# A change to a kernel

A Trainium2 kernel in raw Bass. Each change is traced through the code before it is run; then its result is given, and at the end why.

## The inputs

The reference program's inputs, by name, type and shape:

~~~text
x: float32 [16, 128, 512]
ctx_1024: float32 [16, 128, 256]
fside_BxSx2_0: float32 [16, 128, 2]
L0_xattn_Wq: float32 [512, 512]
L0_xattn_Wkv: float32 [256, 1024]
L0_xattn_Wout: float32 [512, 512]
L0_xattn_bout: float32 [512]
L0_ffn_gate_w: float32 [16, 512]
L0_ffn_bias: float32 [16]
L0_ffn_shared_w1: float32 [352, 512]
L0_ffn_shared_w3: float32 [352, 512]
L0_ffn_shared_w2: float32 [512, 352]
L0_ffn_w1: float32 [16, 352, 512]
L0_ffn_w3: float32 [16, 352, 512]
L0_ffn_w2: float32 [16, 512, 352]
~~~

## The kernel

This version passes the check below. Parts that the changes do not touch are left out, as marked.

~~~python
from contextlib import ExitStack
from math import pi
import concourse.bass as bass
from concourse import mybir
F32 = mybir.dt.float32
F16 = mybir.dt.float16
U32 = mybir.dt.uint32
I32 = mybir.dt.int32
ACT = mybir.ActivationFunctionType
ALU = mybir.AluOpType
AX_X = mybir.AxisListType.X
P = 128
B = 16
DIM, CTX_DIM = 512, 256
KC, KCC = DIM // P, CTX_DIM // P
HEADS, HD = 32, 16
PAIRS = HEADS // 2
STACK = 4 * HD
CH = 4
# ... lines 20 to 23 left out
SUB = 2
COUNTED, TABLED = 6, 12
ROT = HD // 2
E, TOPK = 16, 2
INNER = 352
W13 = 2 * INNER
ICH = [(0, P), (P, P), (2 * P, INNER - 2 * P)]
T = B * P
GROUPS = B * TOPK
LEAST = (T * TOPK) // (SUB * P)
TILES = LEAST + E - 1
SUBS = SUB * TILES
SHARED = B // SUB
EPS = 1e-5
# ... lines 38 to 55 left out
def build(nc, x, ctxT, pos, wq, wkv, wo, bout, gateT, gbias, s13, s2, e13, e2, out):
    with ExitStack() as stack:
        def sb(name, shape, dt=F32):
            return stack.enter_context(nc.sbuf_tensor(name, shape, dt))
        def ps(name, shape, dt=F32):
            return stack.enter_context(nc.psum_tensor(name, shape, dt))
        def sem(name):
            return stack.enter_context(nc.semaphore(name))
        xn2_dram = nc.dram_tensor("xn2_dram", [T, 2 * DIM], F16, kind="Internal").ap()
        xn2T_dram = nc.dram_tensor("xn2T_dram", [T, 2 * DIM], F16, kind="Internal").ap()
        sums_dram = nc.dram_tensor("sums_dram", [HEADS, P], F32, kind="Internal").ap()
        stream = sb("stream", [P, B, DIM])
        used_twice = sb("used_twice", [P, 18 * DIM])
        wq16 = used_twice[:, 0:4 * DIM].bitcast(F16).rearrange("p (a c n) -> p a c n", a=2, c=KC)
        wkv16 = used_twice[:, 4 * DIM:8 * DIM].bitcast(F16).rearrange("p (a c n) -> p a c n", a=2, c=KCC)
# ... lines 71 to 74 left out
        gate16 = sb("gate16", [P, 2, KC, E], F16)
        gbias_sb = sb("gbias_sb", [P, E])
        pos_sb = sb("pos_sb", [P, B, 2])
        ident = sb("ident", [P, P])
        ident16 = sb("ident16", [P, P], F16)
        before = sb("before", [P, P], F16)
        ones16 = sb("ones16", [P, P], F16)
        carrier_dve, carrier_pool = sb("carrier_dve", [P, 1]), sb("carrier_pool", [P, 2 * SUB + 1])
        minus_half = sb("minus_half", [P, 1])
        angle = sb("angle", [P, B, ROT])
        turns = sb("turns", [P, B, ROT])
        cos_t = sb("cos_t", [P, B, HD])
        sin_t = sb("sin_t", [P, B, HD])
        ctx_sb = sb("ctx_sb", [P, 2, KCC, P])
        ctx16 = sb("ctx16", [P, 2, 2, KCC, P], F16)
        stats1, mv1, rstd1 = sb("stats1", [P, 6]), sb("mv1", [P, 2]), sb("rstd1", [P, 1])
        stats2, mv2, rstd2 = sb("stats2", [P, 6]), sb("mv2", [P, 2]), sb("rstd2", [P, 1])
        xn = sb("xn", [P, DIM])
        xnT = sb("xnT", [P, 2, KC, P], F16)
        rot = sb("rot", [P, 2 * DIM])
        swp = sb("swp", [P, 2 * DIM])
# ... lines 96 to 98 left out
        vpad = used_twice_too[:, 0:4 * DIM].rearrange("p (b h d) -> p b h d", b=2, h=HEADS)
        spread16 = sb("spread16", [2 * HEADS, CH, P], F16)
# ... lines 101 to 105 left out
        sums = sb("sums", [HEADS, P])
        recip = sb("recip", [HEADS, P])
        recip16 = sb("recip16", [2 * HEADS, P], F16)
        attn = sb("attn", [P, CH, P])
        attnT = sb("attnT", [P, 2, KC, P], F16)
        xn2 = sb("xn2", [P, 2, DIM])
# ... lines 112 to 142 left out
        in_sub = swp[:].bitcast(F16)[:, 0:GROUPS * SUBS].rearrange("p (g t) -> p g t", t=SUBS)
# ... lines 144 to 153 left out
        w13 = sb("w13", [P, 2, KC, W13])
        w2 = sb("w2", [P, 2, len(ICH), DIM])
        wq_in = w13[:, 0].rearrange("p c n -> p (c n)")[:, 0:KC * DIM].rearrange("p (c n) -> p c n", c=KC)
        wkv_in = w13[:, 1].rearrange("p c n -> p (c n)")[:, 0:KCC * 2 * DIM].rearrange("p (c n) -> p c n", c=KCC)
        wo_in = w2[:].rearrange("p b c n -> p (b c n)")[:, 0:KC * DIM].rearrange("p (c n) -> p c n", c=KC)
        from_at = sb("from_at", [P, 2, SUB], U32)
        to_at = sb("to_at", [P, 2, SUB], U32)
        W2N = len(ICH) * DIM
        each = 2 * (KC * W13 + W2N) // 2
        def split_in(words):
            at = words.bitcast(F16)
            return (at[:, 0:2 * KC * W13].rearrange("p (a c n) -> p a c n", a=2, c=KC),
                    at[:, 2 * KC * W13:].rearrange("p (a c n) -> p a c n", a=2, c=len(ICH)))
# ... lines 167 to 170 left out
        act_g = sb("act_g", [P, INNER])
        hidden = sb("hidden", [P, len(ICH) * P])
        hiddenT = sb("hiddenT", [P, 2, len(ICH), P], F16)
# ... lines 174 to 181 left out
        p_g, p_u, p_hT = p_qk[:, 0:INNER], p_sc[3][:, 0:INNER], p_pv[:, 0:len(ICH) * P]
        p_y = p_sc
        p_rank = p_sc[2][:].rearrange("p (g e) -> p g e", e=E)
        p_total = p_v[:, 0:E]
        p_table = p_v[:, 0:2 * SUBS]
        w_o = sem("w_o"); w_hi = sem("w_hi"); w_lo = sem("w_lo"); ctx_hi = sem("ctx_hi"); ctx_lo = sem("ctx_lo"); w_q = sem("w_q"); w_kv = sem("w_kv"); w_late = sem("w_late"); w_shared = sem("w_shared")
        x_early = sem("x_early"); x_next = sem("x_next"); x_late = sem("x_late"); pos_loaded = sem("pos_loaded")
# ... lines 189 to 195 stand in the diff
        q_rot, k_rot = sem("q_rot"), sem("k_rot")
        q_hi, k_hi = sem("q_hi"), sem("k_hi")
        q_parts, k_parts = sem("q_parts"), sem("k_parts")
# ... lines 199 to 204 left out
        pv_done = sem("pv_done"); weighed_kept = sem("weighed_kept"); recip_step = sem("recip_step")
# ... lines 206 to 208 left out
        wo_done = sem("wo_done"); ln2_step = sem("ln2_step"); rstd2_ready = sem("rstd2_ready")
# ... lines 210 to 223 left out
        x_t = x.rearrange("b p d -> p b d")
        block = stack.enter_context(nc.Block())
        by_pair = vpad.rearrange("p b (m a) d -> p b m (a d)", a=2)
        v_part = bass.AP(by_pair.tensor, by_pair.offset, [by_pair.ap[0], [HEADS * 2 * HD, 2], [4 * HD, PAIRS], [2 * HD + 1, 2], [2, HD]])
        ones_part = bass.AP(by_pair.tensor, by_pair.offset + 1, [by_pair.ap[0], [4 * HD, 2 * PAIRS], [2 * HD - 1, 2], [2, HD]])
        q_part = parts[:, 0:HEADS].rearrange("p h (t u d) -> p h t u d", t=2, u=2)
        k_part = parts[:, HEADS:2 * HEADS]
        k_hi_part = bass.AP(k_part.tensor, k_part.offset, [k_part.ap[0], k_part.ap[1], [3 * HD, 2], [1, HD]])
        k_lo_part = k_part[:, :, HD:3 * HD].rearrange("p h (t d) -> p h t d", t=2)
        def twice_each(rows):
            return rows.rearrange("p (h o d) -> p h o d", o=1, d=HD).broadcast_to([P, HEADS, 2, HD])
# ... lines 235 to 238 left out
        def later(b, n):
            return not isinstance(b, int) or b >= n
        def pipeline(body, eng, first, last, loop_from, loops, ahead=()):
            def step(b, par):
                def on(d, part, *args):
                    if isinstance(b, int) and b + d == 0 and part in ahead:
                        return
                    if not isinstance(b, int) or 0 <= b + d < B:
                        part(b + d, (par + d) % 2, *args)
                body(b, on)
            for b in range(first, loop_from):
                step(b, b % 2)
            with eng.Fori(0, loops) as r:
                for u in range(2):
                    step(r * 2 + (loop_from + u), (loop_from + u) % 2)
            for b in range(loop_from + 2 * loops, last + 1):
                step(b, b % 2)
# ... lines 256 to 258 left out
        def pairs(body, eng, ahead=None, halves=False):
# ... lines 260 to 295 left out
        def _(sp):
            sp.nop().then_inc(xn2_stored, 16)
            sp.dma_start(stream[:, 0:1, :], x_t[:, 0:1, :]).then_inc(x_early, 16)
            sp.dma_start(wkv_in, wkv.rearrange("(c p) n -> p c n", p=P)).then_inc(w_kv, 16)
            sp.dma_start(ctx_sb[:, 0], ctxT[0].rearrange("(c p) t -> p c t", p=P)).then_inc(ctx_loaded, 16)
            sp.dma_start(wq_in, wq.rearrange("(c p) n -> p c n", p=P)).then_inc(w_q, 16)
            sp.wait_ge(ctx_loaded, 16)
            sp.wait_ge(x_early, 16)
            sp.dma_start(ctx_sb[:, 1], ctxT[1].rearrange("(c p) t -> p c t", p=P)).then_inc(ctx_loaded, 16)
            sp.dma_start(stream[:, 1:2, :], x_t[:, 1:2, :]).then_inc(x_early, 16)
            sp.dma_start(stream[:, 2:4, :], x_t[:, 2:4, :]).then_inc(x_next, 16)
# ... lines 307 to 318 left out
            def load_ctx(b, half):
# ... lines 320 to 322 left out
                sp.dma_start(ctx_sb[:, half], ctxT[bass.ds(b, 1)].rearrange("o (c p) t -> p (o c) t", p=P)).then_inc(ctx_loaded, 16)
            def turn_parts(b, par, to, ready, parts_ready, at, half):
                sp.wait_ge(parts_ready, b + 1)
                if later(b, 1):
                    sp.wait_ge(shifted, b * (NCH // 2) - (2 - 2 * half))
                sp.nop().then_inc(turning, 1)
                heads = slice(at + HALF * half, at + HALF * (half + 1))
                sp.dma_start_transpose(to[:, 8 * half:8 * half + 8, :], parts[:, heads, :].rearrange("p h k -> p (h k)")).then_inc(ready[half], 16)
# ... lines 331 to 344 left out
            def load_sums(b, par):
                sp.wait_ge(sums_stored, b * 32 + 32)
                sp.nop().then_inc(turning, 1)
                if later(b, 1):
                    sp.wait_ge(recip_step, b * 3 - 2)
# ... lines 350 to 354 left out
            def step(b, on):
# ... lines 356 to 365 left out
                if isinstance(b, int) and b == B - 1:
                    sp.wait_ge(xn2T_stored, 2 * 16)
                    sp.dma_start(out[T:T + P], stream[:, 0, :]).then_inc(out_stored, 16)
                    for n in range(2):
                        sp.dma_start(xeT[:, n].rearrange("p a c t -> p (a c t)"), xn2T_dram[n * P:(n + 1) * P]).then_inc(sems.xT_loaded[n], 16)
            pipeline(step, sp, 1, B + 5, 8, (B - 2 - 8) // 2)
# ... lines 372 to 375 left out
            def load_weights(j, par, kept):
# ... lines 377 to 379 left out
                sp.dma_start(w13[:, par], e13[bass.ds(e, 1)].rearrange("o (c p) n -> p (o c) n", p=P), **new).then_inc(w13_loaded[par], 16)
                sp.wait_ge(lo2, done * len(ICH))
                sp.dma_start(w2[:, par, 0:2, :], e2[bass.ds(e, 1), 0:2 * P].rearrange("o (c p) n -> p (o c) n", p=P), **new).then_inc(w2_loaded[par], 16)
                sp.dma_start(w2[0:ICH[2][1], par, 2, :], e2[bass.ds(e, 1), 2 * P:INNER].rearrange("o p n -> (o p) n"), **new).then_inc(w2_loaded[par], 16)
# ... lines 384 to 387 left out
            def ahead(j, par, kinds):
                if kinds[0] == "routed" and kinds[2]:
                    load_weights(j + 2, par, True)
            def pair(j, par, kinds):
                if kinds[0] == "shared":
# ... lines 393 to 395 left out
                    for u in range(SUB):
                        n = j * SUB + u
# ... lines 398 to 400 left out
                        sp.dma_start(out[n * P:(n + 1) * P], stream[:, n, :]).then_inc(out_stored, 16)
            pairs(pair, sp, ahead=ahead)
            sp.wait_ge(out_stored, (B + 1) * 16)
# ... lines 404 to 410 stand in the diff
                    pe.wait_ge(negT_ready, b - 1)
                for c in range(KC):
                    mm = pe.transpose(p_tr[:, c, :], xn[:, c * P:(c + 1) * P], ident[:])
                mm.then_inc(xnT_done, 1)
            PARTS = [(0, 0), (0, 1), (1, 0)]
            def product(to, rows, w, c, last):
                for r_part, w_part in PARTS:
                    mm = pe.matmul(to, rows[:, r_part, c, :], w[:, w_part, c, :],
                                   start=(c == 0 and r_part + w_part == 0), stop=(c == last and r_part == 1))
                return mm
            def project_q(b, par, c):
                if c == 0:
                    pe.wait_ge(xnT_lo, b + 1)
                    pe.wait_ge(turned_k, b * 3 + 3)
                    if not later(b, 1):
                        pe.wait_ge(w_lo, KCC + KC)
                mm = product(p_qk[:], xnT, wq16, c, KC - 1)
                if c == KC - 1:
                    mm.then_inc(q_done, 1)
            def project_k(b, par, c):
                if c == 0:
                    pe.wait_ge(ctx_lo, b + 1)
                    if later(b, 1):
                        pe.wait_ge(turned_q, b * 3)
                    else:
                        pe.wait_ge(w_lo, KCC)
                mm = product(p_qk[:], ctx16[:, par], wkv16[:, :, :, 0:DIM], c, KCC - 1)
                if c == KCC - 1:
                    mm.then_inc(k_done, 1)
            def project_v(b, par, c):
                if c == 0:
                    pe.wait_ge(ctx_lo, b + 1)
# ... lines 443 to 449 stand in the diff
            def scores(b, par, cc):
                if cc % 2 == 0:
                    pe.wait_ge(qT_ready[cc // 2], b * 16 + 16)
# ... lines 453 to 455 left out
                elif later(b, 1):
                    pe.wait_ge(exp_ready, b * NCH + (2 * cc - 2))
                for n in range(CH):
                    for a in range(2):
                        rows = slice(a * STACK, (a + 1) * STACK)
                        mm = pe.matmul(p_scored(2 * cc + a)[:, n * P:(n + 1) * P], qT[rows, CH * cc + n, :], kT[rows, CH * cc + n, :], start=True, stop=True)
# ... lines 462 to 469 left out
            def shifted_scores(b, par, cc):
                if cc == 0:
                    pe.wait_ge(negT_ready, b + 1)
                elif cc >= 2:
                    pe.wait_ge(exp_ready, b * NCH + (2 * cc - 2))
                for n in range(CH):
                    for a in range(2):
                        rows = slice(a * STACK, (a + 1) * STACK)
                        pe.matmul(p_scored(2 * cc + a)[:, n * P:(n + 1) * P], kT[rows, CH * cc + n, :], qT[rows, CH * cc + n, :], start=True, stop=False)
                    for a in range(2):
                        rows, at = slice(a * STACK, (a + 1) * STACK), a * STACK + CH * cc + n
                        mm = pe.matmul(p_scored(2 * cc + a)[:, n * P:(n + 1) * P], ident16[rows, at:at + 1].broadcast_to([STACK, P]), negmaxT[rows, :], start=False, stop=True)
                mm.then_inc(shifted, 1)
            def weigh_values(b, par, i):
# ... lines 484 to 490 left out
                for c in (2 * i, 2 * i + 1):
                    at = c % 2 * 2 * P + i % 2 * P
                    for n in range(CH):
                        mm = pe.matmul(p_pv[2 * HD * n:2 * HD * (n + 1), at:at + P], vpad[:, par, head(c, n), :], prob[:, c % RING, n * P:(n + 1) * P],
                                       start=(c % 4 == 0), stop=(c % 4 == 3), skip_group_check=True)
                mm.then_inc(pv_done, 1)
            def spread_recip(b, par):
                if not later(b, 1):
                    pe.wait_ge(consts, 1)
                pe.wait_ge(recip_step, b * 3 + 3)
                for i in range(CH):
                    mm = pe.matmul(p_pv[:, i * P:(i + 1) * P], spread16[:, i, :], recip16[:], start=(i == 0), stop=(i == CH - 1), skip_group_check=True)
                mm.then_inc(spread_done, 1)
            def project_out(b, par, c):
                if c == 0:
                    pe.wait_ge(attnT_lo, b + 1)
                    if not later(b, 1):
                        pe.wait_ge(w_lo, KCC + 2 * KC)
# ... lines 509 to 515 stand in the diff
            def xn2_transpose(b, par):
                pe.wait_ge(xn2_lo, b + 1)
                last_xn, last_neg = (min(b + 6, B), min(b + 4, B)) if isinstance(b, int) else (b + 6, b + 4)
                pe.wait_ge(xnT_lo, last_xn)
# ... lines 520 to 535 left out
            def step(b, on):
                on(0, project_k, 0)
                on(-2, negmax_transpose)
                on(0, project_k, 1)
                on(-2, shifted_scores, 0)
                on(-2, shifted_scores, 1)
# ... lines 542 to 557 stand in the diff
                    pe.wait_ge(lo13, KC)
                    gate(0, 0, 0, 0, "shared")
                on(-1, scores, 1)
                on(0, project_q, 2)
                on(0, project_q, 3)
# ... lines 563 to 569 left out
                if isinstance(b, int) and b == B + 1:
# ... lines 571 to 578 left out
            def rows_by(w, p_out, at, u):
                for c in range(KC):
                    for x_part, w_part in PARTS:
                        mm = pe.matmul(p_out, xeT[:, u, x_part, c, :], w[:, w_part, c, at:at + INNER],
# ... lines 583 to 591 left out
            def up(n, u, j, par, kind):
                rows_by(split["shared" if kind == "shared" else par][0], p_u, INNER, u).then_inc(sems.u_done, 1)
            def hidden_transpose(n):
                pe.wait_ge(sems.hidden_ready, n + 1)
                for c in range(len(ICH)):
                    mm = pe.transpose(p_hT[:, c * P:(c + 1) * P], hidden[:, c * P:(c + 1) * P], ident[:])
                mm.then_inc(sems.hT_done, 1)
            def down(n, u, j, par, kind):
# ... lines 600 to 603 left out
                if kind == "routed":
                    pe.wait_ge(lo2, split_no(j) * len(ICH))
# ... lines 606 to 628 left out
            def pair(j, par, kinds):
                for u in range(SUB):
# ... lines 631 to 645 left out
                    if first:
# ... lines 647 to 649 left out
                        pe.wait_ge(lo2, len(ICH))
# ... lines 651 to 658 left out
            pipeline(step, pe, 0, B + 1, 8, (B - 8) // 2, ahead=[xn_transpose])
# ... lines 660 to 663 left out
        def _(act):
# ... lines 665 to 674 left out
            def q_high(b, par):
                act.wait_ge(q_rot, b + 1)
# ... lines 677 to 679 left out
                act.copy(q_part[:, :, :, 0, :], twice_each(rot[:, 0:DIM])).then_inc(q_hi, 1)
            def k_high(b, par):
# ... lines 682 to 685 left out
                act.copy(k_hi_part, twice_each(rot[:, DIM:2 * DIM])).then_inc(k_hi, 1)
# ... lines 687 to 691 left out
            def weighed_copy(b, par, half):
                act.wait_ge(pv_done, b * 4 + (2 * half + 2))
# ... lines 694 to 696 left out
                act.copy(weighed[:, :, half], p_pv[:].rearrange("p (e n) -> p e n", e=2)).then_inc(weighed_kept, 1)
# ... lines 698 to 702 left out
            def xn2T_copy(b, par):
                act.wait_ge(xn2T_done, b + 1)
                if later(b, 1):
                    act.wait_ge(gate_done, b)
# ... lines 707 to 713 stand in the diff
                    act.wait_ge(xn2T_done, b - 1)
                act.copy(xn2_parts[:, par, 0], xn2[:, par]).then_inc(xn2_hi, 1)
            def ctx_high(b, par):
# ... lines 717 to 720 left out
                act.copy(ctx16[:, par, 0], ctx_sb[:, par]).then_inc(ctx_hi, 1)
            def weights_high(to, rows, chunks, loaded):
                act.wait_ge(loaded, 16)
# ... lines 724 to 730 stand in the diff
                for c in range(KC):
                    act.activation(split["shared"][0][:, 0, c], w13[:, 0, c], ACT.Copy, scale=W_SCALE).then_inc(hi13, 1)
            def split_shared2():
                act.wait_ge(qT_ready[0], B * 16)
                for c, (i, k) in enumerate(ICH):
                    act.activation(split["shared"][1][0:k, 0, c], w2[0:k, 0, c], ACT.Copy, scale=W_SCALE).then_inc(hi2, 1)
# ... lines 737 to 739 left out
            act.dma_start(pos_sb[:], pos).then_inc(pos_loaded, 16)
            weights_high(wkv16, wkv_in, KCC, w_kv)
            ctx_high(0, 0)
            xnT_copy(0, 0)
            act.wait_ge(trig, 4)
# ... lines 745 to 751 stand in the diff
                on(-3, exp, 1)
                on(-3, exp, 2)
                on(-1, xnT_copy)
# ... lines 755 to 765 left out
                if isinstance(b, int) and b == B + 2:
                    gate_act(0)
                on(-6, xn2T_copy)
                if isinstance(b, int) and b == B + 1:
                    split_shared13()
# ... lines 771 to 781 stand in the diff
                    act.activation(gate16[:, 0], gate_sb[:], ACT.Copy, scale=W_SCALE).then_inc(gate_parts, 1)
                if isinstance(b, int) and b == B + 2:
                    split_shared2()
# ... lines 785 to 793 left out
            pipeline(step, act, 0, B + 2, 8, (B - 8) // 2, ahead=[ctx_high, xnT_copy])
# ... lines 795 to 806 left out
            def w13_high(j, par, c):
                if c == 0:
                    if isinstance(j, int) and j == SHARED:
                        act.wait_ge(table_made, 1)
                    act.wait_ge(w13_loaded[par], (j - SHARED - par) * 8 + 16)
                    act.wait_ge(sems.u_done, (j - 1) * SUB)
                act.activation(split[par][0][:, 0, c], w13[:, par, c], ACT.Copy, scale=W_SCALE).then_inc(hi13, 1)
            def w2_high(j, par, c):
                if c == 0:
                    act.wait_ge(w2_loaded[par], (j - SHARED - par) * 16 + 32)
                    act.wait_ge(sems.y_done, (j - 1) * SUB)
                k = ICH[c][1]
                act.activation(split[par][1][0:k, 0, c], w2[0:k, par, c], ACT.Copy, scale=W_SCALE).then_inc(hi2, 1)
# ... lines 820 to 822 left out
            def pair(j, par, kinds):
                n = j * SUB
                split_next = kinds[1] == "routed"
                first, second = (kinds[0] == "shared" and j == at for at in range(2))
# ... lines 827 to 865 left out
        def _(dve):
            def ln(step, per, at, b, rows, stats, mv, rstd_ready, rstd, to, part):
                base = b * per + at
                if part == "stats":
                    dve.bn_stats(stats[:], rows).then_inc(step, 1)
# ... lines 871 to 878 stand in the diff
            def row(b):
                return stream[:, bass.ds(b, 1), :].rearrange("p o d -> p (o d)")
            def ln1_stats(b, par):
                if not later(b, 2):
# ... lines 883 to 903 stand in the diff
            def weights_low(to, rows, chunks, before_them):
                for c in chunks:
                    dve.wait_ge(w_hi, before_them + c + 1)
                    dve.scalar_tensor_tensor(to[:, 1, c], rows[:, c], W_SCALE, to[:, 0, c], ALU.mult, ALU.subtract).then_inc(w_lo, 1)
            def residual(b, par):
                dve.wait_ge(wo_done, b + 1)
                dve.wait_ge(bias_added, b + 1)
                dve.scalar_tensor_tensor(row(b), p_v[:], 1 / W_SCALE, row(b), ALU.mult, ALU.add).then_inc(ln2_step, 1)
            def turn(rows, at, b, done, turned, kept):
# ... lines 913 to 915 left out
                cos_b = cos_t[:, bass.ds(b, 1), :].broadcast_to([P, HEADS, HD])
                dve.tensor_tensor(rot[:, at:at + DIM].rearrange("p (h d) -> p h d", d=HD), rows.rearrange("p (h d) -> p h d", d=HD), cos_b, ALU.mult).then_inc(turned, 1)
                r4 = rows.rearrange("p (h r two) -> p h r two", two=2, r=ROT)
                s4 = swp[:, at:at + DIM].rearrange("p (h r two) -> p h r two", two=2, r=ROT)
                t4 = sin_t[:, bass.ds(b, 1), :].rearrange("p o (r two) -> p o r two", two=2)
                for side in range(2):
                    dve.tensor_tensor(s4[:, :, :, side], r4[:, :, :, 1 - side], t4[:, :, :, side].broadcast_to([P, HEADS, ROT]), ALU.mult).then_inc(turned, 1)
            def q_turn(b, par):
# ... lines 924 to 929 stand in the diff
                    dve.wait_ge(negT_done, b)
                at = CH * (c // 2)
                dve.tensor_reduce(negmax[:, c % 2, at:at + CH], p_scored(c)[:].rearrange("p (h t) -> p h t", t=P),
# ... lines 933 to 938 left out
            def sums_invert(b, par):
                dve.wait_ge(sums_loaded, b * 16 + 16)
                dve.reciprocal(recip[:], sums[:]).then_inc(recip_step, 1)
# ... lines 942 to 948 stand in the diff
                dve.wait_ge(values_moved, b * 32 + 32)
                dve.wait_ge(spread_done, b + 1)
                if later(b, 1):
                    dve.wait_ge(attnT_lo, b)
                dve.tensor_tensor(attn[:], p_pv[:].rearrange("p (c t) -> p c t", t=P), values[:], ALU.mult).then_inc(attn_ready, 1)
            def w2_low(to, par, c):
                k = ICH[c][1]
                dve.scalar_tensor_tensor(to[1][0:k, 1, c], w2[0:k, par, c], W_SCALE, to[1][0:k, 0, c],
                                         ALU.mult, ALU.subtract).then_inc(lo2, 1)
            def w13_low(to, par, c):
# ... lines 959 to 965 stand in the diff
            def split_shared2():
                for c in range(len(ICH)):
                    dve.wait_ge(hi2, c + 1)
# ... lines 969 to 972 left out
            dve.wait_ge(x_early, 16)
            ln1_stats(0, 0)
            ln1_norm(0, 0)
            dve.wait_ge(pos_loaded, 16)
            half = ROT // 2
            for p in range(2):
                for i in range(half):
                    last = dve.tensor_scalar(angle[:, :, p * half + i], pos_sb[:, :, p], 10000.0 ** (-i / half), None, ALU.mult)
            last.then_inc(trig, 1)
            dve.wait_ge(trig, 1)
            dve.tensor_scalar(turns[:], angle[:], 1 / (2 * pi), ROUND, ALU.mult, ALU.add).then_inc(trig, 1)
            dve.wait_ge(trig, 2)
            dve.tensor_scalar(turns[:], turns[:], -ROUND, -2 * pi, ALU.add, ALU.mult).then_inc(trig, 1)
            dve.wait_ge(trig, 3)
            dve.tensor_tensor(turns[:], turns[:], angle[:], ALU.add).then_inc(rot_setup, 1)
# ... lines 988 to 990 left out
            dve.scalar_tensor_tensor(turns[:], angle[:], -1.0, angle[:], ALU.mult, ALU.min).then_inc(rot_setup, 1)
            dve.wait_ge(rot_setup, 3)
            dve.tensor_scalar(turns[:], turns[:], pi / 2, None, ALU.add).then_inc(trig, 1)
            weights_low(wkv16, wkv_in, range(KCC), 0)
# ... lines 995 to 998 left out
            dve.tensor_scalar(cos_p[:, :, :, 1], cos_p[:, :, :, 0], 1 / W_SCALE, None, ALU.mult)
            dve.tensor_scalar(sin_p[:, :, :, 0], sin_p[:, :, :, 1], -1 / W_SCALE, None, ALU.mult).then_inc(tables_ready, 1)
            dve.wait_ge(tables_ready, 1)
# ... lines 1002 to 1010 stand in the diff
                    split_shared13(range(2, KC))
                on(-1, xnT_low)
                on(0, ln1_stats)
                on(-5, ln2_stats)
                on(0, ln1_norm)
                on(-2, row_max, 0)
                on(-2, row_max, 1)
                on(-5, ln2_norm)
# ... lines 1019 to 1024 stand in the diff
                    split_shared13(range(0, 2))
                on(-2, row_max, 6)
                on(-2, row_max, 7)
# ... lines 1028 to 1031 left out
                if isinstance(b, int) and b == 2:
                    weights_low(wo16, wo_in, range(KC), KCC + KC)
                    dve.wait_ge(gate_parts, 1)
                    dve.scalar_tensor_tensor(gate16[:, 1], gate_sb[:], W_SCALE, gate16[:, 0], ALU.mult, ALU.subtract).then_inc(gate_parts, 1)
                if isinstance(b, int) and b == B + 2:
                    split_shared2()
            pipeline(step, dve, 0, B + 2, 8, (B - 8) // 2, ahead=[ln1_stats, ln1_norm, xnT_low, k_turn])
            def hidden_make(n):
# ... lines 1040 to 1043 left out
                dve.tensor_tensor(hidden[:, 0:INNER], p_u, act_g[:], ALU.mult).then_inc(sems.hidden_ready, 1)
            def hT_low(n):
                dve.wait_ge(sems.hT_hi, n + 1)
                dve.tensor_tensor(hiddenT[:, 1], p_hT.rearrange("p (c t) -> p c t", t=P), hiddenT[:, 0], ALU.subtract).then_inc(sems.hT_lo, 1)
            def y_take(n, u, j, par, kind):
                dve.wait_ge(sems.y_done, n + 1)
                if kind == "shared":
                    if not later(n, 1):
                        dve.wait_ge(out_stored, 16)
                    dve.scalar_tensor_tensor(row(n), p_y[u][:], W_SCALE ** -2, row(n), ALU.mult, ALU.add).then_inc(sems.y_ready, 1)
                else:
                    q = n - B
                    if later(j, SHARED + 2):
                        dve.wait_ge(y_added, (j - (SHARED + 1)) * (SUB * 16))
                    dve.tensor_scalar(ye[:, par, u], p_y[u][:], gate_at[:, bass.ds(q, 1)], None, ALU.mult).then_inc(sems.y_ready, 1)
# ... lines 1059 to 1099 left out
            def tiles_make():
                dve.wait_ge(counted, 1)
                rows = SUB * P
# ... lines 1103 to 1130 left out
            def gates_of(part):
                to, of = ((number_at[:, :, 1, :], gate_hi), (gate_lo_at, gate_lo))[part]
# ... lines 1133 to 1135 left out
            def tables():
                dve.wait_ge(table_made, 1)
                then(dve.tensor_scalar(gate_at[:], p_table[:, SUBS:2 * SUBS], W_SCALE ** -3, None, ALU.mult))
                then(dve.scalar_tensor_tensor(token_at[:], p_table[:, 0:SUBS], 0.0, spare_no[:], ALU.is_equal, ALU.mult))
                then(dve.scalar_tensor_tensor(token_at[:], p_table[:, 0:SUBS], float(T), token_at[:], ALU.add, ALU.add))
# ... lines 1141 to 1154 left out
            def beside(n, part):
                for do, *args in routing_work.get((n, part), ()):
# ... lines 1157 to 1161 left out
            def w2_next(j, par, chunks):
                for c in chunks:
                    dve.wait_ge(hi2, split_no(j) * len(ICH) - (len(ICH) - 1 - c))
                    w2_low(split[par], par, c)
            def pair(j, par, kinds):
                for u, split_next, before_hidden, after_hidden in ((0, w13_next, (0, 1), (2, 3)), (1, w2_next, (0, 1), (2,))):
                    n = j * SUB + u
# ... lines 1169 to 1181 left out
                        split_next(j + 1, 1 - par, after_hidden)
                    if kinds[0] == "shared":
                        beside(n, 1)
                    y_take(n, u, j, par, kinds[0])
# ... lines 1186 to 1198 stand in the diff
            pool.memset(minus_half[:], -0.5).then_inc(cleared, 1)
            pool.memset(ident[:], 0.0).then_inc(cleared, 1)
            pool.memset(ident16[:], 0.0).then_inc(cleared, 1)
            pool.wait_ge(cleared, 3)
            for m in (ident, ident16):
                pool.affine_select(out=m[:], in_=m[:], compare_op=ALU.not_equal, fill=1.0, base=0,
                                   pattern=[[-1, P]], channel_multiplier=1).then_inc(cleared, 1)
            pool.wait_ge(cleared, 5)
            pool.nop().then_inc(ident_ready, 1)
            rstd1_make(0, 0)
            ctx_low(0, 0)
            pool.dma_start(bout_sb[:], bout.partition_broadcast(P)).then_inc(w_bout, 16)
            pool.memset(before[:], 1.0).then_inc(cleared, 1)
            pool.memset(ones16[:], 1.0).then_inc(cleared, 1)
            pool.memset(spread16[:], 0.0).then_inc(cleared, 1)
            pool.memset(one_e[:], 1.0).then_inc(cleared, 1)
            pool.iota(row_no[:], [[1, P]], base=0, channel_multiplier=0, allow_small_or_imprecise_dtypes=True).then_inc(cleared, 1)
            pool.iota(token_no[:], [[P, B], [0, TOPK]], base=-T, channel_multiplier=1, allow_small_or_imprecise_dtypes=True).then_inc(cleared, 1)
            pool.iota(expert_no[:], [[1, E]], base=0, channel_multiplier=0, allow_small_or_imprecise_dtypes=True).then_inc(cleared, 1)
            pool.iota(tile_no[:], [[1, SUBS]], base=0, channel_multiplier=0, allow_small_or_imprecise_dtypes=True).then_inc(cleared, 1)
            pool.iota(spare_no[:], [[0, SUBS]], base=0, channel_multiplier=1, allow_small_or_imprecise_dtypes=True).then_inc(cleared, 1)
            pool.wait_ge(cleared, 14)
            pool.affine_select(out=before[:], in_=before[:], compare_op=ALU.is_gt, fill=0.0, base=0,
                               pattern=[[1, P]], channel_multiplier=-1).then_inc(cleared, 1)
            def spread_make(part):
                for i in range(CH):
                    to = spread16[:, i, :].rearrange("p (n d e) -> p n d e", d=HD, e=2)
                    pool.affine_select(out=to, in_=to, compare_op=ALU.not_equal, fill=1 / W_SCALE, base=-i - part * HEADS,
                                       pattern=[[-4, 4], [0, HD], [-HEADS // 2, 2]], channel_multiplier=1).then_inc(cleared, 1)
                pool.wait_ge(cleared, 19 + 4 * part)
            def row(b):
                return stream[:, bass.ds(b, 1), :].rearrange("p o d -> p (o d)")
# ... lines 1231 to 1237 stand in the diff
                pool.tensor_tensor(q_part[:, :, :, 1, :], twice_each(rot[:, 0:DIM]), q_part[:, :, :, 0, :], ALU.subtract).then_inc(q_parts, 1)
            def k_low(b, par):
                pool.wait_ge(k_hi, b + 1)
                pool.tensor_tensor(k_lo_part, twice_each(rot[:, DIM:2 * DIM]), k_hi_part, ALU.subtract).then_inc(k_parts, 1)
            def q_sum(b, par):
                pool.wait_ge(turned_q, b * 3 + 3)
                pool.tensor_tensor(rot[:, 0:DIM], rot[:, 0:DIM], swp[:, 0:DIM], ALU.add).then_inc(q_rot, 1)
            def k_sum(b, par):
                pool.wait_ge(turned_k, b * 3 + 3)
                pool.tensor_tensor(rot[:, DIM:2 * DIM], rot[:, DIM:2 * DIM], swp[:, DIM:2 * DIM], ALU.add).then_inc(k_rot, 1)
            def attnT_low(b, par):
                pool.wait_ge(attnT_hi, b + 1)
                pool.tensor_tensor(attnT[:, 1], attn[:], attnT[:, 0], ALU.subtract).then_inc(attnT_lo, 1)
            def xn2_low(b, par):
                pool.wait_ge(xn2_hi, b + 1)
                pool.tensor_tensor(xn2_parts[:, par, 1], xn2[:, par], xn2_parts[:, par, 0], ALU.subtract).then_inc(xn2_lo, 1)
            def step(b, on):
                on(-2, k_low)
                on(-2, q_sum)
                on(-6, xn2_low)
                on(-2, q_low)
                on(-1, k_sum)
                on(-4, attnT_low)
                on(0, rstd1_make)
                on(-5, rstd2_make)
                on(0, ctx_low)
                on(-2, bias_add)
                if isinstance(b, int) and b in (1, 2):
# ... lines 1266 to 1272 stand in the diff
                pool.wait_ge(from_copied, q + 1)
                if later(j, SHARED + 1):
                    pool.wait_ge(sems.xeT_done, (j - SHARED) * SUB + (u - 1))
                pool.tensor_tensor(carrier_pool[:, u:u + 1], minus_half[:], minus_half[:], ALU.mult)
                pool.indirect_dma_start(out=xe[:, u].rearrange("p a d -> p (a d)"), out_offset=None, in_=xn2_dram,
                                        in_offset=bass.IndirectOffsetOnAxis(ap=from_at[:, par, u:u + 1], axis=0)).then_inc(sems.xe_gathered[u], 16)
            def ahead(j, par, kinds, u):
                if kinds[0] == "routed" and kinds[2]:
                    gather(j + 2, par, u)
            def add_rows(j, par, u):
                q = (j - SHARED) * SUB + u
                pool.tensor_copy(to_at[:, par, u:u + 1], to_rows[:, bass.ds(q, 1)]).then_inc(to_copied, 1)
                pool.wait_ge(to_copied, q + 1)
                pool.wait_ge(sems.y_ready, j * SUB + (u + 1))
                if u or later(j, SHARED + 1):
                    pool.wait_ge(y_added, q * 16)
                pool.tensor_tensor(carrier_pool[:, SUB + u:SUB + u + 1], minus_half[:], minus_half[:], ALU.mult)
                pool.indirect_dma_start(out=out, out_offset=bass.IndirectOffsetOnAxis(ap=to_at[:, par, u:u + 1], axis=0),
                                        in_=ye[:, par, u], in_offset=None, compute_op=ALU.add).then_inc(y_added, 16)
# ... lines 1292 to 1304 left out
            used = pairs(pair, pool, ahead=ahead, halves=True)
            pool.wait_ge(y_added, used * (SUB * 16))
            pool.tensor_tensor(carrier_pool[:, 2 * SUB:2 * SUB + 1], minus_half[:], minus_half[:], ALU.mult)
def kernel(**inputs):
# ... lines 1309 to 1314 left out
    arrays = {
# ... lines 1316 to 1320 left out
        "s13": turned(np.concatenate([w["ffn_shared_w1"], w["ffn_shared_w3"]], axis=0)),
# ... lines 1322 to 1332 left out
~~~

## The check

Each version is built for the chip and then run in the instruction-level simulator with its race detector on. The run must end, and the outputs must be finite and agree with the reference within bounds. A version can fail by a data race, a semaphore race, a deadlock, NaN or inf, wrong values, a read of memory that it has not written, or a refusal by the build. The simulator fills memory that was never written with NaN and refuses most reads of bytes that still belong to an earlier tile.

## Change 1, to the kernel above

~~~diff
--- before.py
+++ after.py
@@ -189,7 +189,7 @@
         ctx_loaded = sem("ctx_loaded")
         cleared = sem("cleared"); ident_ready = sem("ident_ready"); consts = sem("consts"); zeroed = sem("zeroed")
         trig = sem("trig"); sines = sem("sines"); rot_setup = sem("rot_setup"); tables_ready = sem("tables_ready"); w_bout = sem("w_bout");
-        ln1_step = sem("ln1_step"); rstd1_ready = sem("rstd1_ready")
+        ln1_step = sem("ln1_step"); eps1_added = sem("eps1_added"); eps2_added = sem("eps2_added"); rstd1_ready = sem("rstd1_ready")
         xnT_done = sem("xnT_done"); xnT_hi = sem("xnT_hi"); xnT_lo = sem("xnT_lo")
         q_done = sem("q_done"); k_done = sem("k_done"); v_done = sem("v_done"); v_ready = sem("v_ready")
         turned_q, turned_k = sem("turned_q"), sem("turned_k")
@@ -404,7 +404,7 @@
         @block.tensor
         def _(pe):
             def xn_transpose(b, par):
-                pe.wait_ge(ln1_step, b * 4 + 4)
+                pe.wait_ge(ln1_step, b * 3 + 3)
                 if later(b, 1):
                     pe.wait_ge(xnT_lo, b)
                 if later(b, 2):
@@ -443,7 +443,7 @@
                     if later(b, 1):
                         pe.wait_ge(v_ready, b)
                     if later(b, 3):
-                        pe.wait_ge(ln2_step, b * 5 - 14)
+                        pe.wait_ge(ln2_step, b * 4 - 11)
                 mm = product(p_v[:], ctx16[:, par], wkv16[:, :, :, DIM:2 * DIM], c, KCC - 1)
                 if c == KCC - 1:
                     mm.then_inc(v_done, 1)
@@ -509,7 +509,7 @@
                     last_v = B if isinstance(b, int) and b + 3 > B else b + 3
                     pe.wait_ge(v_ready, last_v)
                     if isinstance(b, int) and b + 3 > B:
-                        pe.wait_ge(ln2_step, b * 5 - 4)
+                        pe.wait_ge(ln2_step, b * 4 - 3)
                 mm = product(p_v[:], attnT, wo16, c, KC - 1)
                 if c == KC - 1:
                     mm.then_inc(wo_done, 1)
@@ -542,16 +542,16 @@
                 on(-1, project_v, 0)
                 on(0, xn_transpose)
                 on(-3, spread_recip)
+                on(-2, shifted_scores, 2)
                 on(-1, project_v, 1)
-                on(-2, shifted_scores, 2)
+                on(-2, shifted_scores, 3)
                 on(-2, weigh_values, 0)
-                on(-2, shifted_scores, 3)
                 on(-2, weigh_values, 1)
                 on(0, project_q, 0)
                 on(-5, xn2_transpose)
                 on(-1, scores, 0)
+                on(0, project_q, 1)
                 on(-2, weigh_values, 2)
-                on(0, project_q, 1)
                 on(-2, weigh_values, 3)
                 if isinstance(b, int) and b == B + 1:
                     pe.wait_ge(turned_q, B * 3)
@@ -707,7 +707,7 @@
                     act.wait_ge(xn2T_stored, b * 16)
                 act.copy(xn2T[:], p_xT).then_inc(xn2T_ready, 1)
             def xn2_high(b, par):
-                act.wait_ge(ln2_step, b * 5 + 5)
+                act.wait_ge(ln2_step, b * 4 + 4)
                 if later(b, 1):
                     act.wait_ge(xn2_stored, b * 16)
                 if later(b, 2):
@@ -724,7 +724,7 @@
                 for c in range(chunks):
                     act.activation(to[:, 0, c], rows[:, c], ACT.Copy, scale=W_SCALE).then_inc(w_hi, 1)
             def split_shared13():
-                act.wait_ge(w_shared, 3 * 16)
+                act.wait_ge(w_shared, (KC + len(ICH)) * 16)
                 act.wait_ge(q_done, B)
                 act.wait_ge(k_done, B)
                 act.wait_ge(v_done, B)
@@ -745,7 +745,7 @@
             act.activation(sin_t[:].rearrange("p b (r two) -> p b r two", two=2)[:, :, :, 1], angle[:], ACT.Sin).then_inc(sines, 1)
             act.activation(cos_t[:].rearrange("p b (r two) -> p b r two", two=2)[:, :, :, 0], turns[:], ACT.Sin).then_inc(sines, 1)
             weights_high(wq16, wq_in, KC, w_q)
-            act.dma_start(stream[:, 4:B, :], x_t[:, 4:B, :]).then_inc(x_late, 16)
+            act.dma_start(stream[:, 4:6, :], x_t[:, 4:6, :]).then_inc(x_late, 16)
             act.wait_ge(zeroed, 1)
             def step(b, on):
                 on(-3, exp, 0)
@@ -771,11 +771,15 @@
                 on(-6, keep_logits)
                 on(-5, xn2_high)
                 on(-1, q_high)
-                if isinstance(b, int) and b == 4:
+                if isinstance(b, int) and 4 <= b < 4 + KC:
                     act.wait_ge(w_lo, KCC + 2 * KC)
-                    act.dma_start(w13[:, 0], s13.rearrange("(c p) n -> p c n", p=P)).then_inc(w_shared, 16)
-                    act.dma_start(w2[:, 0, 0:2, :], s2[0:2 * P].rearrange("(c p) n -> p c n", p=P)).then_inc(w_shared, 16)
-                    act.dma_start(w2[0:ICH[2][1], 0, 2, :], s2[2 * P:INNER]).then_inc(w_shared, 16)
+                    act.dma_start(w13[:, 0, b - 4], s13[(b - 4) * P:(b - 3) * P]).then_inc(w_shared, 16)
+                if isinstance(b, int) and 4 <= b < 4 + len(ICH):
+                    i, k = ICH[b - 4]
+                    act.dma_start(w2[0:k, 0, b - 4], s2[i:i + k]).then_inc(w_shared, 16)
+                if isinstance(b, int) and b in (2, 3):
+                    rows = slice(6, 11) if b == 2 else slice(11, B)
+                    act.dma_start(stream[:, rows, :], x_t[:, rows, :]).then_inc(x_late, 16)
                 if isinstance(b, int) and b == 2:
                     weights_high(wo16, wo_in, KC, w_o)
                     act.wait_ge(w_late, 2 * 16)
@@ -871,8 +875,6 @@
                     dve.wait_ge(step, base + 1)
                     dve.memset(carrier_dve[:], 0.0)
                     dve.bn_aggr(mv[:], stats[:]).then_inc(step, 1)
-                    dve.wait_ge(step, base + 2)
-                    dve.tensor_scalar(mv[:, 1:2], mv[:, 1:2], EPS, None, ALU.add).then_inc(step, 1)
                 else:
                     dve.wait_ge(rstd_ready, b + 1)
                     dve.tensor_scalar(to, rows, mv[:, 0:1], rstd[:, 0:1], ALU.subtract, ALU.mult).then_inc(step, 1)
@@ -883,21 +885,23 @@
                     dve.wait_ge(x_early, b * 16 + 16)
                 elif not later(b, 4):
                     dve.wait_ge(x_next, 16)
+                elif not later(b, 6):
+                    dve.wait_ge(x_late, 16)
                 else:
-                    dve.wait_ge(x_late, 16)
-                ln(ln1_step, 4, 0, b, row(b), stats1, mv1, rstd1_ready, rstd1, xn[:], "stats")
+                    dve.wait_ge(x_late, 3 * 16)
+                ln(ln1_step, 3, 0, b, row(b), stats1, mv1, rstd1_ready, rstd1, xn[:], "stats")
             def ln1_norm(b, par):
                 if later(b, 1):
                     dve.wait_ge(xnT_done, b)
-                ln(ln1_step, 4, 0, b, row(b), stats1, mv1, rstd1_ready, rstd1, xn[:], "norm")
+                ln(ln1_step, 3, 0, b, row(b), stats1, mv1, rstd1_ready, rstd1, xn[:], "norm")
             def ln2_stats(b, par):
-                dve.wait_ge(ln2_step, b * 5 + 1)
+                dve.wait_ge(ln2_step, b * 4 + 1)
                 dve.memset(carrier_dve[:], 0.0)
-                ln(ln2_step, 5, 1, b, row(b), stats2, mv2, rstd2_ready, rstd2, xn2[:, par, :], "stats")
+                ln(ln2_step, 4, 1, b, row(b), stats2, mv2, rstd2_ready, rstd2, xn2[:, par, :], "stats")
             def ln2_norm(b, par):
                 if later(b, 2):
                     dve.wait_ge(xn2_lo, b - 1)
-                ln(ln2_step, 5, 1, b, row(b), stats2, mv2, rstd2_ready, rstd2, xn2[:, par, :], "norm")
+                ln(ln2_step, 4, 1, b, row(b), stats2, mv2, rstd2_ready, rstd2, xn2[:, par, :], "norm")
             def xnT_low(b, par):
                 dve.wait_ge(xnT_hi, b + 1)
                 dve.tensor_tensor(xnT[:, 1], p_tr[:], xnT[:, 0], ALU.subtract).then_inc(xnT_lo, 1)
@@ -924,6 +928,12 @@
                 turn(p_qk[:], 0, b, q_done, turned_q, q_parts)
             def k_turn(b, par):
                 turn(p_qk[:], DIM, b, k_done, turned_k, k_parts)
+            def q_sum(b, par):
+                dve.wait_ge(turned_q, b * 3 + 3)
+                dve.tensor_tensor(rot[:, 0:DIM], rot[:, 0:DIM], swp[:, 0:DIM], ALU.add).then_inc(q_rot, 1)
+            def q_low(b, par):
+                dve.wait_ge(q_hi, b + 1)
+                dve.tensor_tensor(q_part[:, :, :, 1, :], twice_each(rot[:, 0:DIM]), q_part[:, :, :, 0, :], ALU.subtract).then_inc(q_parts, 1)
             def row_max(b, par, c):
                 dve.wait_ge(scored, b * (NCH // 2) + (c // 2 + 1))
                 if c == 0 and later(b, 1):
@@ -942,7 +952,9 @@
                 dve.wait_ge(recip_step, b * 3 + 1)
                 if later(b, 1):
                     dve.wait_ge(spread_done, b)
-                dve.tensor_tensor(recip16[0:HEADS], recip[:], recip[:], ALU.max).then_inc(recip_step, 1)
+                if not later(b, 1):
+                    dve.wait_ge(consts, 1)
+                dve.tensor_tensor(recip16[0:HEADS], recip[:], ones16[0:HEADS, :], ALU.mult).then_inc(recip_step, 1)
                 dve.wait_ge(recip_step, b * 3 + 2)
                 dve.tensor_tensor(recip16[HEADS:2 * HEADS], recip[:], recip16[0:HEADS], ALU.subtract).then_inc(recip_step, 1)
             def normalise(b, par):
@@ -959,7 +971,7 @@
                 dve.scalar_tensor_tensor(to[0][:, 1, c], w13[:, par, c], W_SCALE, to[0][:, 0, c],
                                          ALU.mult, ALU.subtract).then_inc(lo13, 1)
             def split_shared13(chunks):
-                dve.wait_ge(w_shared, 3 * 16)
+                dve.wait_ge(w_shared, (KC + len(ICH)) * 16)
                 for c in chunks:
                     dve.wait_ge(hi13, c + 1)
                     w13_low(split["shared"], 0, c)
@@ -1002,9 +1014,8 @@
             dve.tensor_scalar(cos_p[:, :, :, 0], cos_p[:, :, :, 0], 1 / W_SCALE, None, ALU.mult)
             dve.tensor_scalar(sin_p[:, :, :, 1], sin_p[:, :, :, 1], 1 / W_SCALE, None, ALU.mult).then_inc(tables_ready, 1)
             dve.wait_ge(tables_ready, 2)
-            weights_low(wq16, wq_in, range(2), KCC)
+            weights_low(wq16, wq_in, range(KC), KCC)
             k_turn(0, 0)
-            weights_low(wq16, wq_in, range(2, KC), KCC)
             def step(b, on):
                 on(-4, normalise)
                 if isinstance(b, int) and b == B + 2:
@@ -1019,6 +1030,9 @@
                 on(-2, row_max, 2)
                 on(-2, row_max, 3)
                 on(-1, q_turn)
+                if isinstance(b, int) and b == 1:
+                    q_sum(0, 0)
+                    q_low(0, 0)
                 on(-2, row_max, 4)
                 on(-2, row_max, 5)
                 if isinstance(b, int) and b == B + 1:
@@ -1186,13 +1200,15 @@
             pairs(pair, dve)
         @block.gpsimd
         def _(pool):
-            def rstd(step, need, to, mv, ready):
+            def rstd(b, step, need, to, mv, eps_added, ready):
                 pool.wait_ge(step, need)
-                pool.tensor_tensor(to[:], mv[:, 1:2], minus_half[:], ALU.pow).then_inc(ready, 1)
+                pool.tensor_scalar(to[:], mv[:, 1:2], EPS, None, ALU.add).then_inc(eps_added, 1)
+                pool.wait_ge(eps_added, b + 1)
+                pool.tensor_tensor(to[:], to[:], minus_half[:], ALU.pow).then_inc(ready, 1)
             def rstd1_make(b, par):
-                rstd(ln1_step, b * 4 + 3, rstd1, mv1, rstd1_ready)
+                rstd(b, ln1_step, b * 3 + 2, rstd1, mv1, eps1_added, rstd1_ready)
             def rstd2_make(b, par):
-                rstd(ln2_step, b * 5 + 4, rstd2, mv2, rstd2_ready)
+                rstd(b, ln2_step, b * 4 + 3, rstd2, mv2, eps2_added, rstd2_ready)
             def ctx_low(b, par):
                 pool.wait_ge(ctx_hi, b + 1)
                 pool.tensor_tensor(ctx16[:, par, 1], ctx_sb[:, par], ctx16[:, par, 0], ALU.subtract).then_inc(ctx_lo, 1)
@@ -1231,7 +1247,7 @@
             def bias_add(b, par):
                 if not later(b, 1):
                     pool.wait_ge(w_bout, 16)
-                pool.wait_ge(ln1_step, b * 4 + 4)
+                pool.wait_ge(ln1_step, b * 3 + 3)
                 pool.tensor_tensor(row(b), row(b), bout_sb[:], ALU.add).then_inc(bias_added, 1)
             def q_low(b, par):
                 pool.wait_ge(q_hi, b + 1)
@@ -1266,7 +1282,7 @@
                     spread_make(b - 1)
                 if isinstance(b, int) and b == 2:
                     pool.nop().then_inc(consts, 1)
-            pipeline(step, pool, 0, B + 5, 8, (B - 8) // 2, ahead=[rstd1_make, ctx_low])
+            pipeline(step, pool, 0, B + 5, 8, (B - 8) // 2, ahead=[rstd1_make, ctx_low, q_sum, q_low])
             def gather(j, par, u):
                 q = (j - SHARED) * SUB + u
                 pool.tensor_copy(from_at[:, par, u:u + 1], from_rows[:, bass.ds(q, 1)]).then_inc(from_copied, 1)
~~~

### Trace

1. Hunks in order.
 - Two semaphores are added, `eps1_added` and `eps2_added`.
 - PE `xn_transpose` waits on `ln1_step`, now 3 per batch.
 - `project_v` and `project_out` wait on `ln2_step`, now 4 per batch.
 - PE order: `shifted_scores` 2 and 3 move before `project_v` 1 and `weigh_values` 0, and `project_q` 1 moves before `weigh_values` 2.
 - Act `xn2_high` gets a new count, and the `w_shared` total becomes 7*16.
 - The single `x_late` load of `stream[:, 4:B]` becomes 4:6, then 6:11 at b == 2 and 11:16 at b == 3.
 - The shared weights are loaded by chunk at b = 4..7.
 - DVE: the EPS add is dropped, `ln1_stats` gets new thresholds, `q_sum`/`q_low` run for batch 0, `recip16` is a multiply by `ones16`, and all `wq16` lows come before `k_turn(0, 0)`.
 - Pool: EPS is added in `rstd`, `bias_add` gets a new count, and `q_sum`/`q_low` are skipped for batch 0.

2. Do the `ln1_step` counts agree? Per batch there are bn_stats (+1), bn_aggr (+1) and norm (+1). For b = 0, `rstd1_make` needs 2 and `xn_transpose` needs 3. For b = 7 they need 23 and 24; for b = 15, 47 and 48. All match `b * 3 + 2` and `b * 3 + 3`. `bias_add` also uses 3b+3.

3. And `ln2_step`? Residual gives 4b+1, stats 4b+2, aggr 4b+3, norm 4b+4. `ln` waits `base + 1` = 4b+2 before bn_aggr, which is right. `rstd2_make` waits 4b+3 and `xn2_high` 4b+4. `project_v(b)` must follow residual(b-3): 4(b-3)+1 = 4b-11, as written. `project_out` must follow residual(b-1): 4(b-1)+1 = 4b-3, as written.

4. Is the new `rstd` ordered? The EPS add writes `to[:]`, then `pool.wait_ge(eps_added, b + 1)`, then pow in place. The overwrite of rstd1 for batch b comes after `ln1_step` 3b+2, which includes norm(b-1), the last reader. mv1 is read by Pool before `rstd1_ready`. DVE overwrites it only after norm(b), which waits for that semaphore, and `wait_ge(step, base + 1)` covers norm's own read. All operands are SBUF, so GpSimd is permitted. The chain is sound.

5. Shared weights: for b = 4..7, `w13[:, 0, b - 4]` takes [128, 704] from `s13[(b - 4) * P:(b - 3) * P]`. For b = 4..6, w2 takes k = 128, 128, 96 rows. That is seven DMAs, 112 in all. Act's prologue runs integers 0..7 (`loop_from` 8), so none is lost. Both printed waits ask for `(KC + len(ICH)) * 16` = 112, the whole total, so a mixture of partial completions cannot satisfy them early. The old contents of w13 and w2 (wq_in, wkv_in, wo_in) are protected by `act.wait_ge(w_lo, KCC + 2 * KC)`, which comes first on the issuing engine.

6. `q_sum(0, 0)` on DVE at b == 1 follows `on(-1, q_turn)`, which is q_turn(0), and waits turned_q >= 3. `q_low` waits q_hi >= 1, from Act's `on(-1, q_high)` in step 1, fed by `q_rot`. Pool's `on` skips both parts where b + d == 0, so each semaphore receives one increment for batch 0. Pool's `q_sum(1)` needs turned_q 6, after the DVE work. Nothing is doubled.

7. `recip16[0:HEADS]` = recip * ones16, on partitions 0..31 for both inputs and the output. ones16 is memset on Pool before `cleared` 14, and `dve.wait_ge(consts, 1)` follows Pool's nop at step 2. The value equals the old max(recip, recip) rounded to F16. It is written before it is read.

8. `weights_low(wq16, wq_in, range(KC), KCC)` waits w_hi up to 6. Act issues those highs before its loop without needing k_turn. There is no cycle in the printed lines.

9. PE reorder: `shifted_scores` 3 waits for exp_ready b*NCH + 4, now before `project_v` 1 and `weigh_values` 0. Could Act need either before its fourth exp? RING and the Act lines 755 to 765, which place the v copy and later exps, are left out. Whether this closes a cycle is undecided from the printed lines.

10. Now `x_late`. Three DMAs raise it by 16 each: A = rows 4:6 before the loop, B = rows 6:11 in Act step 2, C = rows 11:16 in Act step 3. DVE waits `dve.wait_ge(x_late, 16)` for b = 4, 5 and `3 * 16` for b >= 6. The wait for 48 is the full total and safe. Does the wait for 16 mean that A has landed?

11. First, are B and C held back until A completes? Act executes A's `dma_start`, then `act.wait_ge(zeroed, 1)`, then steps. Beside B and C no printed line waits for x_late. The only printed waits on x_late are in DVE's `ln1_stats`, first for b = 4.

12. Second, can DVE's wait come before B is issued, leaving A as the only source? DVE step 4 runs `on(-1, xnT_low)` before `on(0, ln1_stats)`. `xnT_low(3)` waits xnT_hi >= 4, which comes from Act's `xnT_copy(3)` in Act step 4 (`on(-1, xnT_copy)`). Act step 4 follows the issue of B in step 2 and C in step 3. So at `ln1_stats(4)` A, B and C have all been issued, with nothing ordering A's completion ahead of B's or C's.

13. Does sharing the Act queue order them? The Trainium skill's DMA page says completion is not FIFO per issuing engine: the increments come from up to 16 engines that finish independently, and with two DMAs in flight on one semaphore, early completions of the later one can fill the earlier one's count. For example, 15 from A plus one from B reach 16 while a share of `stream[:, 4:6, :]` has not landed. Then `dve.bn_stats` on row 4 reads bytes not yet loaded. The wait is thus one that different increments can meet.

14. Is that practice found elsewhere in the kernel? For `x_early`, SP issues row 0, then `sp.wait_ge(x_early, 16)`, and only then the second x_early DMA, so the wait for 16 there has a single source. `ctx_loaded` has the same wait between its first two loads. The new x_late DMAs have no such wait.

15. Weighing. The counts, the rstd chain, the shared weights, batch 0's q work and recip16 hold. The PE order stays open on unseen lines. The x_late threshold of 16 is ambiguous on every schedule, since step 12 forces B and C to be issued before the wait. Timing would probably let A land first, so values would likely be right, but a detector judging order rather than luck should report the semaphore. The forecast is a semaphore race at `dve.wait_ge(x_late, 16)`, ahead of any data race on `stream` that follows from it; a hang from the PE reorder is the smaller alternative.

Verdict before the run: it fails with a semaphore race (chance of passing: 10 in 100).

### Result

The version failed with a semaphore race.

~~~text
SemaphoreRace: DVE (I-6912) waits for semaphore $111 x_late >= 16, which can be met by Activation (I-5496) (incremented it to 16) and also by Activation (I-5570) (incremented it to 48): on hardware the wait may pass after either.
~~~

## Trying a fix

Steps 10 to 13 found it: I-5496 is likely the 4:6 load, I-5570 the 11:16 load, and I-6912 waits for `x_late >= 16` in `ln1_stats`. Step 14 shows the cure: Activation must wait for 16 before issuing 6:11, without another semaphore.

~~~diff
--- before.py
+++ after.py
@@ -779,4 +779,6 @@
                     act.dma_start(w2[0:k, 0, b - 4], s2[i:i + k]).then_inc(w_shared, 16)
                 if isinstance(b, int) and b in (2, 3):
+                    if b == 2:
+                        act.wait_ge(x_late, 16)
                     rows = slice(6, 11) if b == 2 else slice(11, B)
                     act.dma_start(stream[:, rows, :], x_t[:, rows, :]).then_inc(x_late, 16)
~~~

With the wait, only the 4:6 load can bring `x_late` to 16; both later loads follow its increments, so DVE's wait for 16 has one meaning and 48 stays the total. The 4:6 load was issued before the loop and depends on nothing in step 2, so the wait closes no cycle. The remaining risk is another fault hidden by the first, such as the moved `shifted_scores` against the left-out Activation lines. Chance of passing: 87 in 100.

The patched version failed with a data race.

~~~text
RaceCondition: Single-core race (core 0)
WRITE(carrier_dve) without proper synchronization with prior op WRITE(carrier_dve) which is DVE instruction #124, but this WRITE is only synchronized with DVE instructions through #123.
Prior Instruction I-6969 : DVE Memset wait:S[ln1_step]>=16 out=[dt.float32@carrier_dve_set:[[1, 128], [1, 1]]] mode=Const constant=0 
Current Instruction I-6972 : DVE Memset wait:S[ln2_step]>=1 out=[dt.float32@carrier_dve_set:[[1, 128], [1, 1]]] mode=Const constant=0 
~~~

### A second try, on top of the first

The first fault is gone: the report is now a data race, which the semaphore race had hidden. In DVE step 5, `ln1_stats(5)` waits for `ln1_step` 16, that is 3*5 + 1, sets `carrier_dve` in I-6969, then runs `bn_aggr`. `ln2_stats(0)` follows at once: I-6972 sets the same carrier behind `ln2_step >= 1`. The wait for 16 covers DVE only through `bn_stats`, #123, not the memset #124. The change removed `dve.wait_ge(step, base + 2)` with the EPS add; that wait had ordered DVE past `bn_aggr`, and so past the memset. A repair can order the second write after the first, or give it a carrier column of its own. Restoring the wait alone serves both norms and the tail without batch arithmetic, and keeps EPS on Pool; a second carrier column would enlarge an allocation.

~~~diff
--- before.py
+++ after.py
@@ -878,4 +878,5 @@
                     dve.memset(carrier_dve[:], 0.0)
                     dve.bn_aggr(mv[:], stats[:]).then_inc(step, 1)
+                    dve.wait_ge(step, base + 2)
                 else:
                     dve.wait_ge(rstd_ready, b + 1)
~~~

For batch 5 the wait asks `ln1_step` for 17, which only `bn_aggr` supplies, so the carrier write in `ln2_stats(0)` comes after #124. The next increment of either step is the norm, later on DVE and behind the wait, so no ambiguity arises. DVE waits for its own earlier instruction, so no cycle closes. The counts of 3 and 4 per batch stay. A fault later in the pipeline or its tail could still show. Chance of passing: 86 in 100.

The patched version passed the check.

The run confirms both patches: the check passes with `x_late` shared and the PE reorder kept, though no chip ran this version. The Activation wait cures the semaphore race. The restored wait closes the carrier race with more order than needed: in the printed lines only `ln1_stats` needs it, where `ln2_stats` follows. It gives up the change's wait-free path past `bn_aggr`. Separate carriers would keep that path. The tries' tie of I-5570 to rows 11:16 rests partly on left-out lines.

## Why change 1 failed

Two rules decide. On the Trainium skill's DMA page, completion is not FIFO per issuing engine, so loads in flight on one semaphore can fill each other's count; an increment not counted is safe once it is ordered after the wait or after the increments counted. The single `x_late` load of 4:B had protected the old wait for 16.

A chip could be harmed there: the page reports stale reads measured with a shared semaphore.

The second rule: a wait on a compute instruction's increment proves that instruction and the earlier compute instructions on its engine, and nothing after it. `base + 1` counts `bn_stats`; the memset of `carrier_dve` comes behind it. Before the change, `base + 2` counted `bn_aggr`, which comes behind the memset. Both memsets write 0.0, so the order reported there decides no value. In the printed lines the restored wait therefore changes no result; it supplies the order that the check asks for.

The trace in hindsight. Steps 10 to 13 decided the first fault. The second was not foreseen: the trace followed the counts and `mv1` but never `carrier_dve`, and did not ask what else the removed wait had ordered.

One detail is false: step 9 puts `shifted_scores` 3 before `project_v` 1, and step 1 can be read the same way. In the diff only `shifted_scores` 2 moves ahead of `project_v` 1; `shifted_scores` 3 stays after it and moves ahead of `weigh_values` 0. The verdict does not rest on this.

Recounted: 3b+3 is 24 at b = 7 and 48 at b = 15; seven shared-weight loads give 112; `w_hi` needs 2+4 = 6.

The deadlock that step 9 left open did not occur: the patched version keeps the PE reorder and passed. No run reported the data race on `stream` that step 15 mentioned; it would have followed from the same wait as the semaphore race.

To carry over. When one DMA load is split into several, check every wait below the new total on its semaphore: a load that the wait does not count must be issued after that wait, or after the loads that it counts have completed. Otherwise that load needs another semaphore, or the wait must ask for the total. When a wait is removed, check everything that it ordered, scratch tiles included.
